# A change to a kernel

A Trainium2 kernel in Tile. Each change is traced through the code before it is run; then its result is given, and at the end why.

## The inputs

The reference program's inputs, by name, type and shape:

~~~text
x: float32 [8, 256, 256]
ctx_768: float32 [8, 256, 192]
mask_BxS2_bk0: bool [8, 256]
L0_attn_wq: float32 [16, 256, 16]
L0_attn_bq: float32 [16, 1, 16]
L0_attn_wk: float32 [16, 256, 16]
L0_attn_bk: float32 [16, 1, 16]
L0_attn_wv: float32 [16, 256, 16]
L0_attn_bv: float32 [16, 1, 16]
L0_attn_wo: float32 [256, 256]
L0_attn_bo: float32 [256]
L0_xattn_Wq: float32 [256, 256]
L0_xattn_bq: float32 [256]
L0_xattn_Wk: float32 [192, 256]
L0_xattn_bk: float32 [256]
L0_xattn_Wv: float32 [192, 256]
L0_xattn_bv: float32 [256]
L0_ffn_gate_w: float32 [256, 8]
L0_ffn_Wg: float32 [8, 256, 512]
L0_ffn_Wu: float32 [8, 256, 512]
L0_ffn_Wd: float32 [8, 512, 256]
L1_attn_Wq: float32 [256, 256]
L1_attn_bq: float32 [256]
L1_attn_Wk: float32 [256, 256]
L1_attn_bk: float32 [256]
L1_attn_Wv: float32 [256, 256]
L1_attn_bv: float32 [256]
L1_attn_Wo: float32 [256, 256]
L1_attn_bo: float32 [256]
L1_xattn_ln_x_g: float32 [192]
L1_xattn_ln_x_b: float32 [192]
L1_xattn_ln_l_g: float32 [256]
L1_xattn_ln_l_b: float32 [256]
L1_xattn_qn_g: float32 [64]
L1_xattn_kn_g: float32 [64]
L1_xattn_Wq: float32 [256, 256]
L1_xattn_Wkv: float32 [512, 192]
L1_xattn_Wlkv: float32 [512, 256]
L1_xattn_Wo: float32 [256, 256]
L1_xattn_bo: float32 [256]
L1_ffn_Wr: float32 [256, 8]
L1_ffn_W1: float32 [8, 256, 1024]
L1_ffn_b1: float32 [8, 1024]
L1_ffn_W2: float32 [8, 1024, 256]
L1_ffn_b2: float32 [8, 256]
L2_attn_w_qkv: float32 [256, 768]
L2_attn_w_out: float32 [256, 256]
L2_xattn_Wq: float32 [256, 512]
L2_xattn_Wk: float32 [192, 512]
L2_xattn_Wv: float32 [192, 512]
L2_xattn_Wo: float32 [512, 256]
L2_xattn_bo: float32 [256]
L2_ffn_Ws1: float32 [256, 128]
L2_ffn_Ws2: float32 [128, 256]
L2_ffn_W1: float32 [8, 256, 128]
L2_ffn_W2: float32 [8, 128, 256]
L2_ffn_Wr: float32 [256, 8]
L3_attn_Wq: float32 [256, 1024]
L3_attn_Wk: float32 [256, 1024]
L3_attn_Wv: float32 [256, 1024]
L3_attn_Wo: float32 [1024, 256]
L3_attn_rel_emb: float32 [32, 16]
L3_xattn_Wq: float32 [256, 1024]
L3_xattn_Wk: float32 [192, 1024]
L3_xattn_Wv: float32 [192, 1024]
L3_xattn_Wo: float32 [1024, 256]
L3_xattn_bo: float32 [256]
L3_ffn_shared_w1: float32 [1024, 256]
L3_ffn_shared_w2: float32 [256, 1024]
L3_ffn_experts_w1: float32 [8, 1024, 256]
L3_ffn_experts_w2: float32 [8, 256, 1024]
L3_ffn_gate_w: float32 [8, 256]
~~~

## The kernel

This version passes the check below. Parts that the changes do not touch are left out, as marked.

~~~python
from contextlib import ExitStack, contextmanager
import numpy as np
import concourse.bass as bass
import concourse.tile as tile
from concourse.ap import dram_disjoint_views
from concourse import mybir
from concourse.masks import make_identity
from concourse._compat import with_exitstack
F32 = mybir.dt.float32
I32 = mybir.dt.int32
U8 = mybir.dt.uint8
AF = mybir.ActivationFunctionType
ALU = mybir.AluOpType
AX = mybir.AxisListType
PSUM = bass.MemoryType.PSUM
P = 128
B, S, D, C = 8, 256, 256, 192
NT = S // P
NB2 = B // 2
# ... lines 20 to 25 stand in the diff
def decoder_kernel(ctx: ExitStack, tc: tile.TileContext, t: dict, out: bass.AP, run=range(12)):
    nc = tc.nc
    const = ctx.enter_context(tc.tile_pool(name="const", bufs=1))
    xpool = ctx.enter_context(tc.tile_pool(name="xpool", bufs=1))
    xtpool = ctx.enter_context(tc.tile_pool(name="xtpool", bufs=6))
    ring = ctx.enter_context(tc.tile_pool(name="ring", bufs=6))
    small = ctx.enter_context(tc.tile_pool(name="small", bufs=4))
    rows = ctx.enter_context(tc.tile_pool(name="rows", bufs=4))
    dram = ctx.enter_context(tc.tile_pool(name="dram", bufs=1, space=bass.MemoryType.DRAM))
    ps = ctx.enter_context(tc.tile_pool(name="ps", bufs=2, space=PSUM))
    by_layer = [None, {}]
    @contextmanager
    def banks(**alias):
        with tc.tile_pool(name="psl", bufs=2, space=PSUM, reuse_waits="tile") as pool:
            by_layer[:] = [pool, alias]
            yield
    def bank(tag, name):
        tag = by_layer[1].get(tag, tag)
        pool = ps if tag in ("mm", "av") else by_layer[0]
        return pool.tile([P, 512], F32, tag=tag, name=name)
    def two_banks(name):
        return by_layer[0].tile([P, 2, 512], F32, tag="st", name=name)
    ident = const.tile([P, P], F32, tag="ident", name="ident")
    make_identity(nc, ident)
    nhalf = const.tile([P, 24], F32, tag="nhalf", name="nhalf")
    nc.gpsimd.memset(nhalf, -0.5)
    iota8 = const.tile([P, 4, E8], F32, tag="iota8", name="iota8")
    nc.gpsimd.iota(iota8, pattern=[[0, 4], [1, E8]], base=0, channel_multiplier=0,
                   allow_small_or_imprecise_dtypes=True)
    sums5 = const.tile([P, 2, B], F32, tag="sums5", name="sums5")
    iotap = const.tile([P, 1], F32, tag="iotap", name="iotap")
    nc.gpsimd.iota(iotap, pattern=[[0, 1]], base=0, channel_multiplier=1,
                   allow_small_or_imprecise_dtypes=True)
    routed = {}
    TT = B * NT
    slots = dram.tile([E8 * B * S, D], F32, tag="slots", name="slots")
    given = dram.tile([NTILES * 256, D], F32, tag="given", name="given")
    cmask = const.tile([P, P], F32, tag="cmask", name="cmask")
    nc.gpsimd.memset(cmask, 0.0)
    nc.gpsimd.affine_select(out=cmask, in_=cmask, compare_op=ALU.is_ge, fill=NEG, base=0,
                            pattern=[[-1, P]], channel_multiplier=1)
    hc = const.tile([P, 6], F32, tag="hc", name="hc")
    nc.sync.dma_start(out=hc, in_=t["strips"])
    def load_cols(name, n):
        a = const.tile([P, n], F32, tag=name, name=f"c_{name}")
        nc.sync.dma_start(out=a, in_=t[name])
# ... lines 72 to 76 left out
    xs = []
    for b in range(B):
        xb = xpool.tile([P, NT, D], F32, tag=f"x{b}", name=f"x{b}")
        nc.sync.dma_start(out=xb, in_=t["x"][b].rearrange("(t p) d -> p t d", p=P))
        xs.append(xb)
    xT = [None] * NB2
    xT_next = [None] * NB2
    def wtile(name):
        return ring.tile([P, 2048], F32, tag="w", name=name)
    def wload(dst, src):
        nc.sync.dma_start(out=dst, in_=src)
    def wpart(w, c0, k, cols, src):
        p = src.shape[0] // k
        v = w[:p, c0:c0 + k * cols].rearrange("p (k c) -> p k c", k=k)
        wload(v, src.rearrange("(k p) c -> p k c", p=p))
# ... lines 92 to 116 left out
    def evac(dst, src):
        turn[0] += 1
        if turn[0] % 3 == 0:
            nc.scalar.copy(dst, src)
        else:
            dve.tensor_copy(dst, src)
    def leave(dst, src):
        if mybir.EngineType.DVE in chains:
            nc.scalar.copy(dst, src)
        else:
            evac(dst, src)
# ... lines 128 to 139 left out
    def transpose_x(b, name):
# ... lines 141 to 144 left out
        for c in range(2):
            for q in range(NT):
                transpose(tr[:, c * S + q * P:c * S + (q + 1) * P],
                                    xs[b][:, q, c * P:(c + 1) * P], ident)
        dst, src = xT_next[p][:, :, off:off + S], tr.rearrange("p (c s) -> p c s", c=2)
        if name == "l4":
            for c in range(2):
                nc.scalar.activation(dst[:, c, :], src[:, c, :], AF.Copy,
                                     accum_out=sums5[:, c, b:b + 1])
        else:
            leave(dst, src)
    def norm_stats(b, y, name):
        return (b, y) + rstd_of([y[:, q, :] for q in range(NT)], f"{name}_{b}")
    def norm_scaled(of):
        b, y, mv, rs = of
        for q in range(NT):
            dve.tensor_scalar(xs[b][:, q, :], y[:, q, :], mv[:, q, 0:1], rs[:, q:q + 1],
# ... lines 162 to 164 left out
    def finish(b, name, last):
        if last:
            nc.sync.dma_start(out=out[b].rearrange("(t p) d -> p t d", p=P), in_=xs[b])
        else:
            transpose_x(b, name)
    def norm_and_transpose(b, y, name, last):
        norm(b, y, name)
        finish(b, name, last)
# ... lines 173 to 190 left out
    def exp_scores(wk, sc, segs, sums, s0, name):
# ... lines 192 to 200 left out
        for i, (q, lo, hi) in enumerate(segs):
            nc.scalar.activation(ex[:, lo:hi], sc[:, lo:hi], AF.Exp, bias=nm[:, i:i + 1],
                                 accum_out=sums[:, q, s0:s0 + 1])
# ... lines 204 to 211 left out
    def softmax_av(wk, sc, segs, v, vcol, d, av, acol, sums, s0, name):
        n = segs[-1][2]
        ex = exp_scores(wk, sc, segs, sums, s0, name)
# ... lines 215 to 224 left out
        at = wk.tile([P, NT, 256], F32, tag="at", name=f"at_{name}", bufs=2)
# ... lines 226 to 230 left out
    def transposed(wk, at, name, aT_bufs=6):
# ... lines 232 to 247 left out
    def add_x(wk, b, po, bo, name):
        if bo is not None:
            xb = wk.tile([P, NT, D], F32, tag="xb", name=f"xb_{name}", bufs=2)
            nc.gpsimd.tensor_tensor(xb, xs[b], bo.unsqueeze(1).to_broadcast([P, NT, D]), ALU.add)
        else:
            xb = xs[b]
# ... lines 254 to 259 left out
    def attention16(li, kind, wq, wk_, wv, wo, tabs=None, kbias=None, bv=None, bo=None, last=False):
# ... lines 261 to 264 left out
        with tc.tile_pool(name=f"wk{li}", bufs=2) as wk:
            vpads, nms = [], []
            for i in range(2):
                vp = wk.tile([P, NT, H, 32], F32, tag=f"vp{i}", name=f"vp{li}_{i}", bufs=1)
                nc.gpsimd.memset(vp, 0.0)
                vpads.append(vp)
                nm = wk.tile([P, NT, P], F32, tag=f"nm{i}", name=f"nm{li}_{i}", bufs=1)
                nc.gpsimd.memset(nm, 0.0)
                nms.append(nm)
# ... lines 274 to 280 left out
            def masked(dst, src, i):
                scale = hc[:, 4 + i % 2:5 + i % 2] if i < 2 else hc[:, i % 2:i % 2 + 1]
                if tabs is not None:
                    dve.scalar_tensor_tensor(dst, src, scale, tabs[:, i], ALU.mult, ALU.add)
                elif kbias is not None:
                    for c in range(2):
                        nc.scalar.activation(dst[:, c, :], src[:, c, :], AF.Identity, scale=scale,
                                             bias=kbias[:, 2 * i + c:2 * i + c + 1])
                elif i < 2:
                    nc.scalar.activation(dst, src, AF.Copy, scale=scale)
                else:
                    nc.scalar.activation(dst, src, AF.Identity, scale=scale, bias=hc[:, i:i + 1])
# ... lines 293 to 314 left out
            def step(i, s, first=lambda: None):
                products = []
                if i + 1 < len(blocks):
# ... lines 318 to 321 left out
                    for q in range(NT):
                        n = P if causal and q == 0 else S
                        lo = q * P if causal else q * S
                        products.append([
# ... lines 326 to 340 left out
                first()
# ... lines 342 to 379 left out
            def attend(i, e, whats):
# ... lines 381 to 384 left out
                for what in whats:
                    for k in range(2):
                        for j in range(4):
                            h, r = 8 * c + 2 * j + e, 32 * j
                            q0 = P if causal and k == 1 else 0
                            first = e == 0 and what == 0 and k == 0
                            matmul(av[r:r + 32, what * S + q0:(what + 1) * S],
                                   vp[:, k, h, :] if what == 0 else ones[:, e, :],
                                   eTs[i, e, j // 2][:, j % 2, k * S:k * S + S - q0],
                                   start=first, stop=e == 1 and what == 1 and k == 1,
# ... lines 395 to 406 left out
            with order_of_text(mybir.EngineType.PE, mybir.EngineType.DVE):
# ... lines 408 to 415 left out
                for i, (b, c) in enumerate(blocks):
# ... lines 417 to 426 left out
                    else:
                        step(i, 0)
                        if b > 0:
                            norm_scaled(ys.pop(b - 1))
# ... lines 431 to 443 left out
                    if b > 0:
                        if c == 0:
                            po = project_out_mm([aTs.pop(b - 1)], wo, f"{li}_{b - 1}")
                        else:
                            finish(b - 1, f"l{li}", last)
# ... lines 449 to 460 left out
                norm(B - 1, project_out(wk, B - 1, [aTs.pop(B - 1)], wo, bo, f"{li}_{B - 1}"), f"l{li}")
                finish(B - 1, f"l{li}", last)
# ... lines 463 to 483 left out
    def unit_transposed(wk, blocks, name, eT=None):
# ... lines 485 to 491 left out
    def attention64(li, H, wq, wk_, wv, wo, scale, kv_of, bo=None, rel=None, last=False, behind=None):
        d = 64
        NG = H // 4
        with tc.tile_pool(name=f"wk{li}", bufs=3) as wk:
            bias = rel
            def project(b, g):
                src, kv = xTb(b), kv_of(b)
                gn = f"{li}_{b}_{g}"
                pq = proj_T(wq, src, g * 256, f"pq_{gn}")
# ... lines 501 to 533 left out
            def turn_over(n):
                ex = exs.pop(n)
                eTs[n] = unit_transposed(wk, [ex[:, 2 * i + q, k * P:(k + 1) * P] for i in range(2)
                                              for k in range(2) for q in range(NT)],
                                         "_".join(map(str, (li,) + units[n])))
            def attend(n):
# ... lines 540 to 543 left out
                av, eT = avs[b, g], eTs.pop(n)
# ... lines 545 to 550 left out
                if c == 1:
                    aT = wk.tile([P, 2, S], F32, tag="aT", name=f"aT_{li}_{b}_{g}", bufs=5)
                    evac(aT, av.rearrange("p (c s) -> p c s", c=2))
                    aTs.setdefault(b, []).append(aT)
                    if g == NG - 1:
                        y = project_out(wk, b, aTs.pop(b), wo, bo, f"{li}_{b}")
                        norm_and_transpose(b, y, f"l{li}", last)
                        if behind is not None:
                            behind(b)
# ... lines 560 to 569 left out
    def top2(L, n, name):
        vals, hots, ids = [], [], []
        cur = L
        for i in range(2):
# ... lines 574 to 583 left out
            vals.append(v)
            hots.append(hot)
            ids.append(ix)
# ... lines 587 to 611 left out
    def top2_gates(p, wr, gates, name, trunc):
        n = 2 * NT
        L = token_logits(xT[p], wr, name)
        vals, hots, _ = top2(L, n, name)
        probs = softmax2(vals, n, name)
        if trunc:
            cut = []
            for i, pr in enumerate(probs):
                c = small.tile([P, n], F32, tag=f"cut{i}", name=f"cut{i}_{name}")
                nc.vector.tensor_scalar(c, pr, 1.0, None, ALU.is_ge)
                cut.append(c)
# ... lines 623 to 631 left out
    def add_expert(p, h, nf, w2, gates, e, name):
        for half in range(2):
            b = 2 * p + half
            py = bank("av", f"py_{name}_{half}")
            for q in range(NT):
                i = half * NT + q
                for f in range(nf):
                    nc.tensor.matmul(py[:, q * D:(q + 1) * D], h[:, f, i * P:(i + 1) * P],
                                     w2[:, f, :], start=(f == 0), stop=(f == nf - 1))
            if gates is None:
                nc.vector.tensor_tensor(xs[b], py.rearrange("p (q d) -> p q d", q=NT), xs[b],
                                        ALU.add)
            else:
                for q in range(NT):
                    nc.vector.scalar_tensor_tensor(
                        xs[b][:, q, :], py[:, q * D:(q + 1) * D],
                        gates[:, half * NT + q, e:e + 1], xs[b][:, q, :], ALU.mult, ALU.add)
    def hidden(p, w1, f, tag, name):
        ph = bank(tag, name)
        for c in range(2):
            nc.tensor.matmul(ph, w1[:, c, f * P:(f + 1) * P], xT[p][:, c, :],
                             start=(c == 0), stop=(c == 1))
        return ph
    def weights16(name, ws):
        w = wtile(name)
        return [wpart(w, 512 * i, 2, 256, src) for i, src in enumerate(ws)]
    def add_biases16(w, table, name):
        tabs = w.rearrange("p (a c s) -> p a c s", a=4, c=2)
        wload(tabs, t[table])
        for i, n in enumerate(("bq", "bk")):
            col = load_cols(f"{name}_{n}", 2)
            for e in range(2):
                part = small.tile([P, 2], F32, tag="bm", name=f"bm_{name}_{n}{e}")
                j = e if n == "bk" else 4 + e
                nc.gpsimd.tensor_tensor(part, col, hc[:, j:j + 1].to_broadcast([P, 2]), ALU.mult)
                for c in range(2):
                    nc.gpsimd.tensor_scalar(tabs[:, 2 * i + e, c, :], tabs[:, 2 * i + e, c, :],
                                            part[:, c:c + 1], None, ALU.add)
        return tabs
    def l0_attn(last):
        wq, wk_, wv, wo = weights16("w0a", [t[f"L0_attn_{n}"] for n in ("wq", "wk", "wv", "wo")])
        kbias = const.tile([P, 4, 2], F32, tag="kb0", name="kb0")
        for i, n in enumerate(("bq", "bk")):
            col = load_cols(f"L0_attn_{n}", 2)
            for e in range(2):
                j = e if n == "bk" else 4 + e
                nc.gpsimd.tensor_tensor(kbias[:, 2 * i + e, :], col,
                                        hc[:, j:j + 1].to_broadcast([P, 2]), ALU.mult)
                if n == "bk":
                    nc.gpsimd.tensor_tensor(kbias[:, 2 + e, :], kbias[:, 2 + e, :],
                                            hc[:, 2 + e:3 + e].to_broadcast([P, 2]), ALU.add)
        attention16(0, "bias", wq, wk_, wv, wo, kbias=kbias.rearrange("p i c -> p (i c)"),
                    bv=load_row("L0_attn_bv", D), bo=load_row("L0_attn_bo", D), last=last)
    def clear_slots():
        routed["clear"] = True
        zero = wtile("zero")
        nc.gpsimd.memset(zero, 0.0)
# ... lines 689 to 694 stand in the diff
        wk_ = wpart(w, 512, 2, 256, t["L0_xattn_Wk"])
        wv = wpart(w, 1024, 2, 256, t["L0_xattn_Wv"])
        bq, bk = load_cols("L0_xattn_bq", 2), load_cols("L0_xattn_bk", 2)
        bqs = const.tile([P, 2], F32, tag="bqs1", name="bqs1")
        nc.gpsimd.tensor_scalar(bqs, bq, 1.0 / 16.0, None, ALU.mult)
        bv = load_row("L0_xattn_bv", D)
        clear_slots()
        with tc.tile_pool(name="wk1", bufs=3) as wk:
            for b in range(B):
                nm = f"1_{b}"
                kv = ctxTb(b)
                pq = proj_T(wq, xTb(b), 0, f"pq_{nm}")
                qg = wk.tile([P, 2, S], F32, tag="qg", name=f"qg_{nm}")
                for c in range(2):
                    nc.scalar.activation(qg[:, c, :], pq[:, c * S:(c + 1) * S], AF.Identity,
                                         bias=bqs[:, c:c + 1], scale=1.0 / 16.0)
                pk = proj_T(wk_, kv, 0, f"pk_{nm}")
                kg = wk.tile([P, 2, S], F32, tag="kg", name=f"kg_{nm}")
                for c in range(2):
                    nc.vector.tensor_scalar(kg[:, c, :], pk[:, c * S:(c + 1) * S], bk[:, c:c + 1],
                                            None, ALU.add)
                pv = proj_tok(wv, kv, 0, f"pv_{nm}")
                vg = wk.tile([P, NT, D], F32, tag="vg", name=f"vg_{nm}")
                nc.vector.tensor_tensor(vg, pv.rearrange("p (q d) -> p q d", q=NT),
                                        bv.unsqueeze(1).to_broadcast([P, NT, D]), ALU.add)
                sc = bank("sc", f"sc_{nm}")
                for q in range(NT):
                    for c in range(2):
                        nc.tensor.matmul(sc[:, q * S:(q + 1) * S], qg[:, c, q * P:(q + 1) * P],
                                         kg[:, c, :], start=(c == 0), stop=(c == 1))
                av = bank("av", f"av_{nm}")
                sums = small.tile([P, NT, 1], F32, tag="sums", name=f"sums_{nm}")
                softmax_av(wk, sc, ALL_KEYS, vg, 0, D, av, 0, sums, 0, nm)
                rc = small.tile([P, NT, 1], F32, tag="rc", name=f"rc_{nm}")
                nc.vector.reciprocal(rc, sums)
                y = wk.tile([P, NT, D], F32, tag="y", name=f"y_{nm}", bufs=2)
                for q in range(NT):
                    nc.vector.scalar_tensor_tensor(y[:, q, :], av[:, q * D:(q + 1) * D], rc[:, q, :],
                                                   xs[b][:, q, :], ALU.mult, ALU.add)
                norm_and_transpose(b, y, "l1", last)
    def l0_ffn(last):
        NF = 4
        wr = load_router("L0_ffn_gate_w")
        with tc.tile_pool(name="wk2", bufs=2) as wk:
            gates = []
            for p in range(NB2):
# ... lines 741 to 753 left out
                gates.append(g)
            for e in range(E8):
                wa, wb = wtile(f"w2a_{e}"), wtile(f"w2b_{e}")
# ... lines 757 to 759 left out
                for p in range(NB2):
# ... lines 761 to 768 left out
                    if e == E8 - 1:
                        for half in range(2):
                            norm_and_transpose(2 * p + half, xs[2 * p + half], "l2", last)
    def l1_attn(last):
        wq, wk_, wv, wo = weights16("w3a", [t[f"L1_attn_{n}"] for n in ("Wq", "Wk", "Wv", "Wo")])
        tabs = add_biases16(wtile("w3t"), "alibi", "L1_attn")
        attention16(3, "alibi", wq, wk_, wv, wo, tabs=tabs, bv=load_row("L1_attn_bv", D),
                    bo=load_row("L1_attn_bo", D), last=last)
    def l1_xattn(last):
        H, d = 4, 64
        wa, wb = wtile("w4a"), wtile("w4b")
# ... lines 780 to 788 left out
        with tc.tile_pool(name="wk4", bufs=2) as wk:
            m32 = wk.tile([P, B * S // 4], I32, tag="m32", name="m32", bufs=1)
# ... lines 791 to 793 left out
            def front_stats(b):
# ... lines 795 to 797 left out
                front[b] = {"stats": [
                    (src, n, name) + rstd_of([src[:, q, :] for q in range(NT)], name)
                    for src, n, name in ((xs[b], D, f"l{nm}"), (cb, C, f"c{nm}"))]}
            def front_norms(b):
                nm, zs = f"4_{b}", []
                for src, n, name, mv, rs in front[b].pop("stats"):
                    z = wk.tile([P, NT, n], F32, tag=f"z{n}", name=f"z_{name}", bufs=1)
                    for q in range(NT):
                        dve.tensor_scalar(z[:, q, :], src[:, q, :], mv[:, q, 0:1], rs[:, q:q + 1],
                                          ALU.subtract, ALU.mult)
                    zs.append(z)
# ... lines 809 to 813 left out
            def front_sources(b):
                nm = f"4_{b}"
                for i, (z, w, tag) in enumerate(zip(front[b].pop("z"), (P, CK), ("lT", "cT"))):
# ... lines 817 to 852 left out
            def front_values(b):
                nm, f = f"4_{b}", front[b]
                vg = wk.tile([P, 2 * NT, 256], F32, tag="vg4", name=f"vg_{nm}")
                for i, (w, s) in enumerate(((wkv, f.pop("cT")), (wlkv, f.pop("lT")))):
# ... lines 857 to 860 left out
            def front_heads(b):
                nm, f = f"4_{b}", front[b]
                raw = f.pop("raw")
# ... lines 864 to 891 left out
            def turn_over(n):
                b, c, q = units[n]
                ex = exs.pop(n)[0]
# ... lines 895 to 899 left out
            def attend(n):
# ... lines 901 to 903 left out
                vg, eT = front[b]["v"], eTs.pop((b, c))
# ... lines 905 to 913 left out
                if c == 1:
                    aTs[b] = wk.tile([P, 2, S], F32, tag="aT", name=f"aT_4_{b}")
                    nc.scalar.copy(aTs[b], avs.pop(b).rearrange("p (c s) -> p c s", c=2))
                    del front[b]
            with order_of_text(mybir.EngineType.PE, mybir.EngineType.DVE):
# ... lines 919 to 925 left out
                for n in range(len(units) + 5):
# ... lines 927 to 929 left out
                    if j == 0 and b - 2 in ys:
                        norm_scaled(ys.pop(b - 2))
                    if b + 1 < B:
                        (front_sources, front_project, front_values, front_heads)[j](b + 1)
                    if b + 2 < B:
                        if j == 2:
                            front_stats(b + 2)
                        elif j == 3:
# ... lines 938 to 944 left out
                    if j == 3 and b > 0:
                        y = project_out(wk, b - 1, [aTs.pop(b - 1)], wo, bo, f"4_{b - 1}")
                        ys[b - 1] = norm_stats(b - 1, y, "l4")
                    if j == 0 and b > 1:
                        finish(b - 2, "l4", last)
                        if b == 2 and not last:
# ... lines 951 to 954 left out
    def choose(b0, b1):
        n = b1 - b0
        if not chosen:
            chosen["wr"] = load_router("L1_ffn_Wr")
            chosen["row"] = const.tile([P, 2, B], I32, tag="row5", name="row5")
# ... lines 960 to 971 left out
        vals, _, ids = top2(L, n, f"5_{b0}")
# ... lines 973 to 977 left out
    def fetch(j):
        got = []
        for n in ("w1", "w2", "b"):
            w = wtile(f"w5_{n}_{j}") if n != "b" else rows.tile([P, D + 8], F32, tag="row",
# ... lines 982 to 985 left out
            got.append(w)
        chosen["w", j] = got
    def l1_ffn(last):
# ... lines 989 to 996 left out
        with tc.tile_pool(name="wk5", bufs=2) as wk, order_of_text(mybir.EngineType.PE):
# ... lines 998 to 1014 left out
            def fall(j):
                b, k, h = j // 2, j % 2, hs.pop(j)
                _, w2, bs = chosen.pop(("w", j))
                w2, b2 = w2.rearrange("p (f d) -> p f d", f=NF), bs[:, :D]
                py = bank("av", f"py_5_{j}")
                for q in range(NT):
                    for f in range(NF):
                        matmul(py[:, q * D:(q + 1) * D], h[:, f, q * P:(q + 1) * P], w2[:, f, :],
                               start=(f == 0), stop=(f == NF - 1))
                ty = wk.tile([P, NT, D], F32, tag="ty", name=f"ty_5_{j}")
                nc.vector.tensor_tensor(ty, py.rearrange("p (q d) -> p q d", q=NT),
                                        b2.unsqueeze(1).to_broadcast([P, NT, D]), ALU.add)
                nc.vector.scalar_tensor_tensor(xs[b], ty, chosen["prob"][:, k, b:b + 1], xs[b],
                                               ALU.mult, ALU.add)
            for j in range(2 * B):
# ... lines 1030 to 1036 left out
                elif j == 1:
                    choose(4, B)
                if k == 0 and b > 0:
                    finish(b - 1, "l5", last)
                fall(j)
                if k == 1:
                    norm(b, xs[b], "l5")
            finish(B - 1, "l5", last)
    def l2_attn(last):
        wq, wk_, wv, wo = weights16("w6a", [t[f"L2_attn_{n}"] for n in ("wq", "wk", "wv", "w_out")])
        attention16(6, "causal", wq, wk_, wv, wo, last=last)
    def l2_xattn(last):
        wa, wb = wtile("w7a"), wtile("w7b")
# ... lines 1050 to 1054 left out
        attention64(7, 8, wq, wk_, wv, wo, 0.125, ctxTb, bo=load_row("L2_xattn_bo", D), last=last)
    def l2_ffn(last):
        wr = load_router("L2_ffn_Wr")
        tiles = [wtile("w8a"), wtile("w8b"), wtile("w8c")]
        w1s, w2s = [], []
        for e in range(E8 + 1):
            w, c0 = tiles[e // 4], (e % 4) * 512
            w1s.append(wpart(w, c0, 2, P, t["L2_ffn_Ws1"] if e == 0 else t["L2_ffn_W1"][e - 1]))
            w2s.append(wpart(w, c0 + 256, 1, D, t["L2_ffn_Ws2"] if e == 0 else t["L2_ffn_W2"][e - 1]))
        with tc.tile_pool(name="wk8", bufs=3) as wk:
# ... lines 1065 to 1080 left out
            count = small.tile([P, 1], I32, tag="count8", name="count8", bufs=1)
# ... lines 1082 to 1084 left out
            routed_ = nc.values_load(count[0:1, 0:1], min_val=0, max_val=2 * B * S)
            with tc.If(routed_ > 0):
# ... lines 1087 to 1089 left out
            for b in range(B):
                norm_and_transpose(b, xs[b], "l8", last)
    def relative_bias():
        W = S + P
        w = wtile("w9r")
        hot, emb, line = w[:32, 0:512], w[:32, 512:528], w[:16, 1024:1536]
# ... lines 1096 to 1103 left out
        for g in range(4):
            src = lines[4 * g:4 * g + 4]
            win = bass.AP(src.tensor, src.offset + P - 1, [[511, P], [512 * P, 4], [1, W]])
            nc.sync.dma_start(out=bias[:, 4 * g:4 * g + 4, :], in_=win)
        rel9.append(bias)
    def l3_attn(last):
        ws = [wtile(f"w9{c}") for c in "abcd"]
# ... lines 1111 to 1116 left out
        attention64(9, 16, wq, wk_, wv, wo, 1.0, xTb, rel=rel9[0], last=last)
    def l3_xattn(last):
        ws = [wtile(f"w10{c}") for c in "abcd"]
# ... lines 1120 to 1124 left out
        attention64(10, 16, wq, wk_, wv, wo, 0.125, ctxTb, bo=load_row("L3_xattn_bo", D), last=last,
                    behind=lambda b: route_pair(b // 2, xT_next[b // 2]) if b % 2 and not last else None)
    before = allones = k256 = e2048 = tile_no = place_no = None
    def route_setup():
        def keep(shape, name, dt=F32):
            return routed["pool"].tile(shape, dt, tag=name, name=f"{name}11")
        nonlocal before, allones, k256, e2048, tile_no, place_no
        before = keep([P, P], "before")
# ... lines 1133 to 1135 left out
        allones = keep([P, P], "allones")
        nc.gpsimd.memset(allones, 1.0)
        k256 = keep([P, E8], "k256")
        nc.gpsimd.tensor_scalar(k256, iota8[:, 0, :], 256.0, None, ALU.mult)
        e2048 = keep([P, E8], "e2048")
        nc.gpsimd.tensor_scalar(e2048, iota8[:, 0, :], float(B * S), None, ALU.mult)
        tile_no = keep([P, NTILES], "tile_no")
        nc.gpsimd.iota(tile_no, pattern=[[1, NTILES]], base=0, channel_multiplier=0,
                       allow_small_or_imprecise_dtypes=True)
        place_no = keep([P, NT], "place_no")
# ... lines 1146 to 1149 left out
        routed["keep"] = keep
        routed["wr"] = load_router("L3_ffn_gate_w")
        routed["hot"] = [keep([P, TT, E8], f"hot{k}") for k in range(2)]
        routed["share"] = [keep([P, TT], f"share{k}") for k in range(2)]
        routed["rank"] = keep([P, TT, E8], "rank")
        count = keep([P, E8], "count")
# ... lines 1156 to 1158 left out
    def route_pair(p, xTp):
        r, n, nm = routed, 2 * NT, f"11_{p}"
        part = slice(n * p, n * (p + 1))
        L = token_logits(xTp, r["wr"], nm)
        vals, hots, _ = top2(L, n, nm)
        both = small.tile([P, n, E8], F32, tag="both", name=f"both_{nm}")
        nc.vector.tensor_tensor(both, hots[0], hots[1], ALU.add)
        bank_ = bank("tr", f"rank_{nm}")
        flat = both.rearrange("p i e -> p (i e)")
        w = n * E8
        nc.tensor.matmul(bank_[:, 0:w], before, flat, start=True, stop=True)
        nc.tensor.matmul(bank_[:, w:2 * w], allones, flat, start=True, stop=True)
        pre = bank_[:, 0:w].rearrange("p (i e) -> p i e", e=E8)
        tot = bank_[:, w:2 * w].rearrange("p (i e) -> p i e", e=E8)
        for i in range(n):
            nc.vector.tensor_tensor(r["rank"][:, n * p + i, :], pre[:, i, :], r["count"], ALU.add)
            nc.vector.tensor_tensor(r["count"], tot[:, i, :], r["count"], ALU.add)
        place = small.tile([P, n, E8], F32, tag="place", name=f"place_{nm}")
        nc.vector.tensor_tensor(place, r["rank"][:, part, :],
                                e2048.unsqueeze(1).to_broadcast([P, n, E8]), ALU.add)
        for k in range(2):
            at = small.tile([P, n, E8], F32, tag=f"at{k}", name=f"at{k}_{nm}")
            nc.vector.tensor_tensor(at, hots[k], place, ALU.mult)
            row = small.tile([P, n], F32, tag=f"atr{k}", name=f"atr{k}_{nm}")
            nc.vector.tensor_reduce(row, at, AX.X, ALU.add)
            rowi = small.tile([P, n], I32, tag=f"ati{k}", name=f"ati{k}_{nm}")
            nc.vector.tensor_copy(rowi, row)
            for i in range(n):
                nc.gpsimd.indirect_dma_start(
                    out=r["views"][2 * (n * p + i) + k],
                    out_offset=bass.IndirectOffsetOnAxis(ap=rowi[:, i:i + 1], axis=0),
                    in_=xs[2 * p + i // NT][:, i % NT, :], in_offset=None)
            nc.gpsimd.tensor_copy(r["hot"][k][:, part, :], hots[k])
        for k, pr in enumerate(softmax2(vals, n, nm)):
            nc.gpsimd.tensor_copy(r["share"][k][:, part], pr)
    def route_tiles():
        keep, count = routed["keep"], routed["count"]
        over = keep([P, E8, E8], "over")
        nc.vector.tensor_tensor(over, count.unsqueeze(2).to_broadcast([P, E8, E8]),
                                k256.unsqueeze(1).to_broadcast([P, E8, E8]), ALU.is_gt)
        tiles = keep([P, E8], "tiles")
        nc.vector.tensor_reduce(tiles, over, AX.X, ALU.add)
        ends = [keep([P, 8 + E8], f"ends{k}") for k in range(2)]
        for c in ends:
            nc.gpsimd.memset(c[:, 0:8], 0.0)
        nc.vector.tensor_copy(ends[0][:, 8:], tiles)
        for k in range(3):
# ... lines 1206 to 1211 stand in the diff
        nc.vector.tensor_scalar(no, tile_no, last_, None, ALU.min)
        full = [P, NTILES, E8]
        of = keep(full, "of")
        past = keep(full, "past")
        nob = no.unsqueeze(2).to_broadcast(full)
        nc.vector.tensor_tensor(of, start.unsqueeze(1).to_broadcast(full), nob, ALU.is_le)
        nc.vector.tensor_tensor(past, end.unsqueeze(1).to_broadcast(full), nob, ALU.is_le)
        nc.vector.tensor_tensor(of, of, past, ALU.subtract)
        def of_tile(values, name):
            prod = keep(full, f"{name}p")
            nc.vector.tensor_tensor(prod, of, values.unsqueeze(1).to_broadcast(full), ALU.mult)
            v = keep([P, NTILES], name)
            nc.vector.tensor_reduce(v, prod, AX.X, ALU.add)
            return v
        wrow = of_tile(iota8[:, 0, :], "wrow")
        nc.vector.tensor_scalar(wrow, wrow, float(P), iotap, ALU.mult, ALU.add)
        wrowi = keep([P, NTILES], "wrowi", I32)
        nc.vector.tensor_copy(wrowi, wrow)
        base = keep([P, E8], "base")
        nc.vector.scalar_tensor_tensor(base, start, -256.0, e2048, ALU.mult, ALU.add)
        first = of_tile(base, "first")
        nc.vector.scalar_tensor_tensor(first, no, 256.0, first, ALU.mult, ALU.add)
        top = keep([P, E8], "top")
        nc.vector.scalar_tensor_tensor(top, count, 1.0, e2048, ALU.subtract, ALU.add)
        most = of_tile(top, "most")
        both = [P, NTILES, NT]
        xrow = keep(both, "xrow")
        nc.vector.tensor_tensor(xrow, first.unsqueeze(2).to_broadcast(both),
                                place_no.unsqueeze(1).to_broadcast(both), ALU.add)
        nc.vector.tensor_tensor(xrow, xrow, most.unsqueeze(2).to_broadcast(both), ALU.min)
        xrowi = keep(both, "xrowi", I32)
        nc.vector.tensor_copy(xrowi, xrow)
        where = []
        for k in range(2):
            hot, rank = routed["hot"][k], routed["rank"]
            if k == 0:
                nc.vector.scalar_tensor_tensor(rank, start.unsqueeze(1).to_broadcast([P, TT, E8]),
                                               256.0, rank, ALU.mult, ALU.add)
            nc.vector.tensor_tensor(hot, hot, rank, ALU.mult)
            at = keep([P, TT], f"back{k}")
            nc.vector.tensor_reduce(at, hot, AX.X, ALU.add)
# ... lines 1253 to 1259 stand in the diff
            routed["pool"] = ctx.enter_context(tc.tile_pool(name="route", bufs=1))
# ... lines 1261 to 1272 stand in the diff
                        in_offset=bass.IndirectOffsetOnAxis(ap=wrowi[:, j:j + 1], axis=0))
                fetched[j] = w
            def shared_weights(name):
                w = [wtile(f"w11{c}_{name}") for c in "ab"]
                wload(w[0].rearrange("p (c f) -> p c f", c=2),
                      t["L3_ffn_shared_w1"].rearrange("(c p) f -> p c f", p=P))
                wload(w[1].rearrange("p (f d) -> p f d", f=NF),
                      t["L3_ffn_shared_w2"].rearrange("(f p) d -> p f d", p=P))
                return w
            def perceptron(srcs, w, name):
                w1 = w[0].rearrange("p (c f) -> p c f", c=2)
                w2 = w[1].rearrange("p (f d) -> p f d", f=NF)
                h = wk.tile([P, NF, S], F32, tag="h", name=f"h11_{name}", bufs=3)
                for g in range(NF // 2):
                    ph = bank("mm" if g % 2 else "sc", f"ph11_{name}_{g}")
                    for i in range(2):
                        for c in range(2):
                            f = 2 * g + i
                            nc.tensor.matmul(ph[:, i * S:(i + 1) * S], w1[:, c, f * P:(f + 1) * P],
                                             srcs[c], start=(c == 0), stop=(c == 1))
                    nc.scalar.activation(h[:, 2 * g:2 * g + 2, :].rearrange("p a s -> p (a s)"), ph,
                                         AF.Silu)
                py = bank("av", f"py11_{name}")
                for q in range(NT):
                    for f in range(NF):
                        nc.tensor.matmul(py[:, q * D:(q + 1) * D], h[:, f, q * P:(q + 1) * P],
                                         w2[:, f, :], start=(f == 0), stop=(f == NF - 1))
                return py.rearrange("p (q d) -> p q d", q=NT)
            placed = {}
            def load_tile(j):
                xg = wk.tile([P, NT, D], F32, tag="xg", name=f"xg_{j}", bufs=3)
                for q in range(NT):
                    nc.gpsimd.indirect_dma_start(
                        out=xg[:, q, :], out_offset=None, in_=slots,
                        in_offset=bass.IndirectOffsetOnAxis(ap=xrowi[:, j, q:q + 1], axis=0))
                placed[j] = xg
            def turn_tile(j):
                xg = placed[j]
                tr = bank("tr", f"xgtr_{j}")
                for c in range(2):
                    for q in range(NT):
                        nc.tensor.transpose(tr[:, c * S + q * P:c * S + (q + 1) * P],
                                            xg[:, q, c * P:(c + 1) * P], ident)
# ... lines 1316 to 1329 stand in the diff
                i = b * NT + q
                nc.gpsimd.indirect_dma_start(
# ... lines 1332 to 1367 stand in the diff
                    n = -(-len(todo) // max(B - 1 - b, 1))
                    for item in todo[:n]:
                        gather(*item)
# ... lines 1371 to 1385 stand in the diff
    with banks():
        for b in range(B):
            transpose_x(b, "in")
    nc.sync.dma_start(out=ctxT, in_=t["ctxT"].rearrange("(c p) n -> p c n", p=CK))
    layers = [l0_attn, l0_xattn, l0_ffn, l1_attn, l1_xattn, l1_ffn,
              l2_attn, l2_xattn, l2_ffn, l3_attn, l3_xattn, l3_ffn]
    biases = ExitStack()
    pool9, rel9 = [], []
    for i in run:
        xT[:] = xT_next
        if i == 10:
            routed["pool"] = ctx.enter_context(tc.tile_pool(name="route", bufs=1))
        if i in (7, 9) and not pool9:
            pool9.append(biases.enter_context(tc.tile_pool(name="bias", bufs=1)))
        with banks(**({"tr": "mm", "sc": "mm"} if i in (0, 3, 4, 6, 7, 9, 10) else {})):
            layers[i](i == run[-1])
        if i == 9:
            biases.close()
def _cols(v, n):
    return np.ascontiguousarray(v.reshape(n, P).T)
def _strips():
    z = np.zeros((4, 32, 6), np.float32)
    z[:, :16, 0] = z[:, 16:, 1] = 1.0
    z[:, 17, 2] = z[:, 1, 3] = 1.0
    z[:, :, 4:] = 0.25 * z[:, :, :2]
    return z.reshape(P, 6)
def _tables():
    slopes = (1.0 / 2.0 ** (np.arange(16, dtype=np.float32) / np.float32(16))).astype(np.float32)
    pos = np.arange(S, dtype=np.float32)
    tab = np.zeros((P, 4, 2, S), np.float32)
    for h in range(16):
        c, j, e = h // 8, h % 8 // 2, h % 2
        r = 32 * j + 16 * (1 - e)
        tab[r + 1, 2 + e, c] = 1.0
        tab[r, e, c] = 1.0
        tab[r + 1, e, c] = -slopes[h] * pos
        tab[r, 2 + e, c] = slopes[h] * pos
    return tab
def _gains(f):
    g = np.zeros((P, 10), np.float32)
    for i, (n, w) in enumerate((("ln_l_g", P), ("ln_l_b", P), ("ln_x_g", CK), ("ln_x_b", CK))):
        g[:w, 2 * i:2 * i + 2] = f[f"L1_xattn_{n}"].reshape(2, w).T
    for i, n in enumerate(("qn_g", "kn_g")):
        g[:, 8 + i] = np.tile(f[f"L1_xattn_{n}"], 2)
    return g
def _buckets():
# ... lines 1432 to 1509 left out
~~~

## The check

Each version is built for the chip and then run in the instruction-level simulator with its race detector on. The run must end, and the outputs must be finite and agree with the reference within bounds. A version can fail by a data race, a semaphore race, a deadlock, NaN or inf, wrong values, a read of memory that it has not written, or a refusal by the build. The simulator fills memory that was never written with NaN and refuses most reads of bytes that still belong to an earlier tile. Tile gives a tile its slot at its first write; tiles of one tag take their slots in the order in which the code first writes them, while other ready work may be reordered; a deadlock over slots is found when the kernel is built. The race detector takes semaphore waits and drains, with what follows from them, as order. Queue order serves between TensorE's matmuls and transposes, except in the row-tile case below; on another engine it does not order a compute instruction's write after an earlier compute instruction's read, whatever the distance. It also counts as data races, when nothing orders them, two engines on one PSUM bank and 32-partition quadrant, reads included; two matmuls from different row tiles of one tiling mode into one bank and quadrant; and two Pool instructions in which different Q7 cores both read or both write the same 16 partitions, the cores being counted from each operand's start partition. A wait on an engine's compute instruction covers its earlier compute instructions. Most reads of SBUF or PSUM bytes last written under another tensor's name are refused, padding included.

## Change 1, to the kernel above

~~~diff
--- before.py
+++ after.py
@@ -20,6 +20,7 @@
 CK = C // 2
 E8 = 8
 NTILES = 2 * B * S // 256 + E8 - 1
+ALWAYS = 19
 NEG = -1.0e30
 LN_EPS = 1e-5
 @with_exitstack
@@ -689,6 +690,7 @@
         n = E8 * B * S // 16
         for i in range(16):
             nc.sync.dma_start(out=slots[i * n:(i + 1) * n].rearrange("(p r) d -> p (r d)", p=P), in_=zero)
+        nc.sync.dma_start(out=given[ALWAYS * 256:].rearrange("(p r) d -> p (r d)", p=P), in_=zero)
     def l0_xattn(last):
         w = wtile("w0x")
         wq = wpart(w, 0, 2, 256, t["L0_xattn_Wq"])
@@ -1206,6 +1208,8 @@
             s_, d_ = ends[k % 2], ends[1 - k % 2]
             nc.vector.tensor_tensor(d_[:, 8:], s_[:, 8:], s_[:, 8 - 2 ** k:8 + E8 - 2 ** k], ALU.add)
         start, end = ends[1][:, 7:7 + E8], ends[1][:, 8:]
+        total = keep([P, 1], "total", I32)
+        nc.vector.tensor_copy(total, end[:, E8 - 1:])
         last_ = keep([P, 1], "lastt")
         nc.vector.tensor_scalar(last_, end[:, E8 - 1:], 1.0, None, ALU.subtract)
         no = keep([P, NTILES], "no")
@@ -1253,7 +1257,7 @@
             w = keep([P, TT], f"backi{k}", I32)
             nc.vector.tensor_copy(w, at)
             where.append(w)
-        return wrowi, xrowi, where
+        return wrowi, xrowi, where, total
     def l3_ffn(last):
         NF = 8
         if "pool" not in routed:
@@ -1261,12 +1265,12 @@
             route_setup()
             for p in range(NB2):
                 route_pair(p, xT[p])
-        wrowi, xrowi, where = route_tiles()
+        wrowi, xrowi, where, total = route_tiles()
         share = routed["share"]
         with tc.tile_pool(name="wk11", bufs=2) as wk:
             fetched = {}
-            def fetch_weights(j):
-                w = [wtile(f"w11{c}_{j}") for c in "ab"]
+            def fetch_weights(j, w=None):
+                w = w or [wtile(f"w11{c}_{j}") for c in "ab"]
                 for k in range(2):
                     nc.gpsimd.indirect_dma_start(
                         out=w[k], out_offset=None, in_=t[f"L3_ffn_w{k + 1}"],
@@ -1316,14 +1320,10 @@
                 xgT = wk.tile([P, 2, S], F32, tag="xgT", name=f"xgT_{j}")
                 nc.vector.tensor_copy(xgT, tr.rearrange("p (c s) -> p c s", c=2))
                 placed[j] = [xgT[:, c, :] for c in range(2)]
-            mixed, got = {}, {}
-            def mix_tile(b):
-                mixed[b] = wk.tile([P, NT, D], F32, tag="mix", name=f"mix_{b}", bufs=8)
-                return mixed[b]
+            got = {}
             def shared(b):
                 py = perceptron(xTb(b), w, f"s{b}")
-                src = mixed.get(b, xs[b])
-                nc.vector.tensor_tensor(mixed.get(b) or mix_tile(b), py, src, ALU.add)
+                nc.vector.tensor_tensor(xs[b], py, xs[b], ALU.add)
             def gather(b, k, q):
                 if q == 0:
                     got[b, k] = wk.tile([P, NT, D], F32, tag=f"got{k}", name=f"got{k}_{b}", bufs=3)
@@ -1332,36 +1332,44 @@
                     out=got[b, k][:, q, :], out_offset=None, in_=given,
                     in_offset=bass.IndirectOffsetOnAxis(ap=where[k][:, i:i + 1], axis=0))
             def combine(b):
-                src = mixed.get(b, xs[b])
-                if b not in mixed:
-                    mix_tile(b)
                 for k in range(2):
                     for q in range(NT):
                         i = b * NT + q
-                        nc.vector.scalar_tensor_tensor(mixed[b][:, q, :], got[b, k][:, q, :],
-                                                       share[k][:, i:i + 1], src[:, q, :],
+                        nc.vector.scalar_tensor_tensor(xs[b][:, q, :], got[b, k][:, q, :],
+                                                       share[k][:, i:i + 1], xs[b][:, q, :],
                                                        ALU.mult, ALU.add)
-                    src = mixed[b]
             FIRST = 3
-            w = shared_weights("s0")
-            for j in range(2):
-                load_tile(j)
-                fetch_weights(j)
-            for b in range(FIRST):
-                shared(b)
-            turn_tile(0)
-            for j in range(NTILES):
-                if j + 2 < NTILES:
-                    load_tile(j + 2)
-                    fetch_weights(j + 2)
-                elif j + 2 == NTILES:
-                    w = shared_weights("s1")
-                if j + 1 < NTILES:
-                    turn_tile(j + 1)
-                py = perceptron(placed.pop(j), fetched.pop(j), str(j))
+            def work_tile(j, w):
+                py = perceptron(placed.pop(j), w, str(j))
                 yo = wk.tile([P, NT, D], F32, tag="yo", name=f"yo_{j}")
                 nc.vector.tensor_copy(yo, py)
                 nc.sync.dma_start(out=given[j * 256:(j + 1) * 256].rearrange("(q p) d -> p q d", p=P), in_=yo)
+            w = shared_weights("s0")
+            for j in range(2):
+                fetch_weights(j)
+            for b in range(FIRST - 1):
+                shared(b)
+            used = nc.values_load(total[0:1, 0:1], min_val=0, max_val=NTILES)
+            with tc.If(used > ALWAYS):
+                for j in range(ALWAYS, NTILES):
+                    load_tile(j)
+                    turn_tile(j)
+                    fetch_weights(j, [wk.tile([P, 2048], F32, tag=f"wx{c}", name=f"wx{c}_{j}", bufs=1)
+                                      for c in "ab"])
+                    work_tile(j, fetched.pop(j))
+            for j in range(2):
+                load_tile(j)
+            shared(FIRST - 1)
+            turn_tile(0)
+            for j in range(ALWAYS):
+                if j + 2 < ALWAYS:
+                    load_tile(j + 2)
+                    fetch_weights(j + 2)
+                elif j + 2 == ALWAYS:
+                    w = shared_weights("s1")
+                if j + 1 < ALWAYS:
+                    turn_tile(j + 1)
+                work_tile(j, fetched.pop(j))
             todo = [(b, k, q) for b in range(B) for k in range(2) for q in range(NT)]
             for b in range(FIRST, B + 1):
                 if b < B:
@@ -1371,15 +1379,15 @@
                         if item[1:] == (1, NT - 1):
                             combine(item[0])
                             if item[0] < b:
-                                norm_and_transpose(item[0], mixed[item[0]], "l11", last)
+                                norm_and_transpose(item[0], xs[item[0]], "l11", last)
                     todo = todo[n:]
-                    ahead = b in mixed
+                    ahead = (b, 0) in got
                     shared(b)
                     if ahead:
-                        norm_and_transpose(b, mixed[b], "l11", last)
+                        norm_and_transpose(b, xs[b], "l11", last)
                     else:
                         pace = small.tile([P, 1], F32, tag="pace", name=f"pace_{b}")
-                        nc.gpsimd.tensor_copy(pace, mixed[b][:, 0, 0:1])
+                        nc.gpsimd.tensor_copy(pace, xs[b][:, 0, 0:1])
     ctxT = const.tile([CK, 2, B * S], F32, tag="ctxT", name="ctxT")
     def ctxTb(b):
         return [ctxT[:, c, b * S:(b + 1) * S] for c in range(2)]
~~~

### Trace

1. The hunks in the diff's order.
 - `ALWAYS = 19` is a new constant beside `NTILES` = 2·8·256/256 + 7 = 23.
 - `clear_slots` gains a 17th DMA, from `zero` into `given[ALWAYS * 256:]`.
 - `route_tiles` gains `total`, an I32 [P,1] tile in the route pool, and returns it.
 - `fetch_weights` takes optional destination tiles.
 - `mixed` and the tag "mix" (8 bufs) go; `shared` and `combine` now update `xs[b]` in place.
 - The tile loop body becomes `work_tile`. Tiles 19..22 move under `tc.If(used > ALWAYS)`, with new tags "wxa"/"wxb" (1 buf), ahead of tiles 0..18.
 - The tail tests `(b, 0) in got` instead of `b in mixed`, and it norms and paces from `xs[b]`.

2. Shape of the new clear. `given` has 23·256 = 5888 rows and the slice starts at row 4864, leaving 1024 rows. `(p r) d -> p (r d)` with p=128 gives r=8 and a width of 8·256 = 2048, which is the width of `wtile("zero")`. The DMA is HWDGE without a cast, with few large runs. `zero` is filled by `memset` before it is read. In bounds and legal.

3. Does anything put rows into `given` ahead of this clear, so that zeros could land on results? The only other printed writer is the `yo` DMA in `work_tile`, in layer 11. The clear is traced earlier, and Tile orders the write-after-write on that tensor. A hidden line decides where `clear_slots` is called when layer 1 is not in `run`. `slots` needs the same call for its own rows, and the clear sits in that same function. What is printed shows no path that skips one and not the other.

4. `total`. For k=0 the destination is `ends[1]`, for k=1 `ends[0]`, and for k=2 `ends[1]`, so the final prefix sums lie in `ends[1][:, 8:]`. `end[:, E8 - 1:]` is column 15, shape [P,1], matching `total`. The copy F32 to I32 on VectorE is the form already used for `wrowi`. The value is the sum of ceil(count/256), at most 23. Since 4096 choices are shared out it is at least 16, inside `min_val=0, max_val=NTILES`. Partition 0 is valid because the `allones` matmul gives every partition the same count. `values_load(total[0:1, 0:1])` has the form of the one in `l2_ffn`, and its read follows a write under the same name.

5. Are 19 unconditional tiles enough when the branch is not taken? With used ≤ 19, every real row lies in tiles 0..18, so `where` never exceeds 19·256−1 = 4863. The gather is on the whole of `given`, and its last 1024 rows hold zeros. With used = 20, tiles 19..22 run: `no` = min(j, 19), so tiles 20..22 recompute tile 19 into rows nobody gathers. With used = 23 all four are real. Expert lookup for clamped tiles stays valid, since start ≤ used−1 < end holds for the last nonempty expert. Both branches give the right values.

6. Inside the If, first trip j=19: `load_tile(19)` writes "xg" (3 bufs), and `turn_tile(19)` pops nothing but replaces `placed[19]`. `fetch_weights(19, [...])` gets a nonempty list, so `w or [...]` keeps it and the ring is not touched. `work_tile(19, fetched.pop(19))` consumes both. Trip j=20 needs "wxa" again with one buffer. Its previous readers are the matmuls of tile 19, issued earlier, so a wait and no cycle. Last trip j=22 leaves `placed` and `fetched` with only keys 0 and 1 of `fetched`, set before the If.

7. Could slots held across the If block it? Ring before it: s0a, s0b, 0a, 0b, 1a, 1b, exactly 6. The body asks for none of "w". It uses "xg", "xgT", "h", "yo", "wx" and banks "tr", "sc", "mm", "av". Of "h", the tiles of `shared(0)` and `shared(1)` have their last reader, the `py` matmuls, before the If. No "xg" exists yet, because `load_tile(0)` and `load_tile(1)` come after the If. After it, `shared(2)` reads s0. Then j=0 fetches 2a/2b, which take the s0 slots after that last reader. At j=17, `j + 2 == ALWAYS` requests s1 tiles in the slots of tile 16, already consumed. No cycle is seen.

8. The middle and last trips of the main loop: j=9 loads and fetches 11, turns 10 and works 9. At j=17 `turn_tile(18)` runs, and at j=18 neither branch fires and tile 18 is worked. `fetched` holds 18 from j=16. All keys exist.

9. Space. "wx" adds 2·8192 = 16384 bytes per partition in wk11, while "mix" frees 8·2·256·4 = 16384 bytes. The route pool gains one small [P,1] tile, padded to 32 bytes. The whole total cannot be formed from printed lines, but growth is 32 bytes. PSUM tags are unchanged: mm, av, tr and sc at 2 each make 8 banks.

10. `xs[b]` in place: who else still wants the old bytes? The scatters in `route_pair` read `xs[2 * p + i // NT][:, i % NT, :]`. `shared(0)` now overwrites xs[0] on VectorE much sooner than before. This is write-after-DMA-read on a tracked tile, so Tile makes VectorE wait on the DMA's semaphore. The views name only the output side. The expert inputs come from `slots`, and the shared perceptron reads `xTb(b)`, a separate transposed tile, so neither sees the update.

11. Operands: `tensor_tensor(xs[b], py, xs[b])` has one PSUM and one SBUF input, the form already in `add_expert`. The in-place `scalar_tensor_tensor` reads and writes the same elements at the same addresses. Every operand starts at partition 0, so the quadrant hazard of the Trainium skill's VectorE page does not arise.

12. The tail by hand: 32 items. b=3: n = 32/4 = 8, batches 0 and 1 are combined and normed; `shared(3)`, not ahead. b=4: n = 24/3 = 8, batches 2 and 3 normed; `shared(4)`, not ahead. b=5: n = 16/2 = 8, 4 normed, 5 combined; `(5, 0) in got` is true, then `shared(5)` and norm. b=6: n = 8, batches 6 and 7 combined; 6 ahead. b=7: nothing left, `(7, 0)` still in `got`, so ahead. Each n ends on a whole batch, so presence in `got` means combined, as `b in mixed` did. Each batch gets one shared term, two expert terms and one norm.

13. `norm_and_transpose(b, xs[b], ...)` norms in place, the l8 form. Statistics are complete before `tensor_scalar` overwrites, on tracked tiles. The `pace` copy on Pool reads a [P,1] piece of xs[b] after `shared`. The later `combine` write waits for it as a tracked write-after-read.

14. What remains is the If as a unit with DMAs, PSUM rotation and `reuse_waits="tile"` inside. The Trainium skill does not say how the branch balances its semaphores; Tile owns them, and lines 1087 to 1089 of the earlier If are left out. No printed line breaks it.

15. Weighing: no certain fault was found. The riskiest new access is the gather from `given` when the If is skipped, closed by `where`, which then never exceeds 4863 (step 5). Next is the early in-place write of `xs[b]` behind the scatters, closed by tile tracking. Residual doubt lies in the large conditional block, which would show as a deadlock or a race. The forecast is a pass.

Verdict before the run: it passes the check (chance of passing: 79 in 100).

### Result

The version passed the check.

## Why change 1 passed

A near version deadlocked:

~~~text
DeadlockException: Deadlock detected!
Tile xg_19_22332 (needed by I-22331, BassTileConditionalBlock from kernel.py::1372) is waiting for a slot of tag 'xg' of pool 'wk11' (bufs=3); only 1 of that tag's slots is held (by xg_1_22163), but this control-flow block can't start until as many are free as its body uses.
If the tiles on a line above must be live at the same time, raise bufs= for their tag or give some of them another tag.
  line 1520, in kernel: with tile.TileContext(nc) as tc:
~~~

From that version to this one (the hunks that bear on the fault; 2 others are left out):

~~~diff
--- before.py
+++ after.py
@@ -1269,6 +1270,6 @@
         with tc.tile_pool(name="wk11", bufs=2) as wk:
             fetched = {}
-            def fetch_weights(j):
-                w = [wtile(f"w11{c}_{j}") for c in "ab"]
+            def fetch_weights(j, w=None):
+                w = w or [wtile(f"w11{c}_{j}") for c in "ab"]
                 for k in range(2):
                     nc.gpsimd.indirect_dma_start(
@@ -1320,12 +1321,8 @@
                 nc.vector.tensor_copy(xgT, tr.rearrange("p (c s) -> p c s", c=2))
                 placed[j] = [xgT[:, c, :] for c in range(2)]
-            mixed, got = {}, {}
-            def mix_tile(b):
-                mixed[b] = wk.tile([P, NT, D], F32, tag="mix", name=f"mix_{b}", bufs=8)
-                return mixed[b]
+            got = {}
             def shared(b):
                 py = perceptron(xTb(b), w, f"s{b}")
-                src = mixed.get(b, xs[b])
-                nc.vector.tensor_tensor(mixed.get(b) or mix_tile(b), py, src, ALU.add)
+                nc.vector.tensor_tensor(xs[b], py, xs[b], ALU.add)
             def gather(b, k, q):
                 if q == 0:
@@ -1336,45 +1333,42 @@
                     in_offset=bass.IndirectOffsetOnAxis(ap=where[k][:, i:i + 1], axis=0))
             def combine(b):
-                src = mixed.get(b, xs[b])
-                if b not in mixed:
-                    mix_tile(b)
                 for k in range(2):
                     for q in range(NT):
                         i = b * NT + q
-                        nc.vector.scalar_tensor_tensor(mixed[b][:, q, :], got[b, k][:, q, :],
-                                                       share[k][:, i:i + 1], src[:, q, :],
+                        nc.vector.scalar_tensor_tensor(xs[b][:, q, :], got[b, k][:, q, :],
+                                                       share[k][:, i:i + 1], xs[b][:, q, :],
                                                        ALU.mult, ALU.add)
-                    src = mixed[b]
             FIRST = 3
-            def work_tiles(first, last_, behind=lambda: None):
-                for j in range(first, last_):
-                    if j + 2 < last_:
-                        load_tile(j + 2)
-                        fetch_weights(j + 2)
-                    elif j + 2 == last_:
-                        behind()
-                    if j + 1 < last_:
-                        turn_tile(j + 1)
-                    py = perceptron(placed.pop(j), fetched.pop(j), str(j))
-                    yo = wk.tile([P, NT, D], F32, tag="yo", name=f"yo_{j}")
-                    nc.vector.tensor_copy(yo, py)
-                    nc.sync.dma_start(out=given[j * 256:(j + 1) * 256].rearrange("(q p) d -> p q d", p=P), in_=yo)
-            def begin_tiles(first):
-                for j in range(first, first + 2):
-                    load_tile(j)
-                    fetch_weights(j)
+            def work_tile(j, w):
+                py = perceptron(placed.pop(j), w, str(j))
+                yo = wk.tile([P, NT, D], F32, tag="yo", name=f"yo_{j}")
+                nc.vector.tensor_copy(yo, py)
+                nc.sync.dma_start(out=given[j * 256:(j + 1) * 256].rearrange("(q p) d -> p q d", p=P), in_=yo)
             w = shared_weights("s0")
-            begin_tiles(0)
-            for b in range(FIRST):
+            for j in range(2):
+                fetch_weights(j)
+            for b in range(FIRST - 1):
                 shared(b)
-            turn_tile(0)
             used = nc.values_load(total[0:1, 0:1], min_val=0, max_val=NTILES)
             with tc.If(used > ALWAYS):
-                begin_tiles(ALWAYS)
-                turn_tile(ALWAYS)
-                work_tiles(ALWAYS, NTILES)
-            again = []
-            work_tiles(0, ALWAYS, lambda: again.append(shared_weights("s1")))
-            w = again[0]
+                for j in range(ALWAYS, NTILES):
+                    load_tile(j)
+                    turn_tile(j)
+                    fetch_weights(j, [wk.tile([P, 2048], F32, tag=f"wx{c}", name=f"wx{c}_{j}", bufs=1)
+                                      for c in "ab"])
+                    work_tile(j, fetched.pop(j))
+            for j in range(2):
+                load_tile(j)
+            shared(FIRST - 1)
+            turn_tile(0)
+            for j in range(ALWAYS):
+                if j + 2 < ALWAYS:
+                    load_tile(j + 2)
+                    fetch_weights(j + 2)
+                elif j + 2 == ALWAYS:
+                    w = shared_weights("s1")
+                if j + 1 < ALWAYS:
+                    turn_tile(j + 1)
+                work_tile(j, fetched.pop(j))
             todo = [(b, k, q) for b in range(B) for k in range(2) for q in range(NT)]
             for b in range(FIRST, B + 1):
~~~

The riskiest place is the entry to `with tc.If(used > ALWAYS):`. The near version ran `begin_tiles(0)` first, so `xg_1` was loaded before the block, while its reader, the turn of tile 1, stood in `work_tiles(0, ALWAYS, ...)` after it. The near body loads tiles 19 to 22, which use all 3 slots of tag 'xg'. The message gives the rule: the block can't start until as many slots are free as its body uses. `xg_1` could not be released before the block, nor the block start before its release.

Here only `fetch_weights(j)` for tiles 0 and 1 runs before the block. `load_tile(0)`, `load_tile(1)` and `turn_tile(0)` follow it, so no 'xg' or 'xgT' slot is held at entry.

The ring would likely block in the same way (not run alone): weights 0 and 1 hold 4 of its 6 slots, and s0 holds 2 for the later `shared(FIRST - 1)`. The body therefore takes weights from "wxa" and "wxb" in `wk11`. Those cost 2·8192 = 16384 bytes, exactly what the 8 removed "mix" tiles gave back.

When the block is skipped, the `zero` DMA into `given[ALWAYS * 256:]` leaves rows 4864 to 5887 written for gathers declared over all of `given`.

The trace in hindsight. The forecast was right. Step 7 decided it: it counted the full ring of 6, saw that the body asks for none of "w", and found "No "xg" exists yet". It looked for a cycle and did not state the rule that all the slots of 'xg' that the body uses must be free at entry; its facts satisfy that rule all the same. It did not close 'xgT' and "yo" separately; neither is written before the block. Step 3 leaned on unseen call sites, and step 14 left the block's semaphores open because lines of the earlier If are left out. The pass settles the build side of that doubt, its simulator side on the path that this run took, and both sides for the in-place writes of `xs[b]`. It settles nothing about the chip.

To carry over. When tiles are used inside a Tile conditional block, count for each tag the slots the body uses and check that at least as many are left free by the tiles that are written before the block, not used in it, and last read after it.
